# A change to a kernel

A Trainium2 kernel in raw Bass. Each change is traced through the code before it is run; then its result is given, and at the end why.

## The inputs

From the reference program:

~~~python
kernel_name = 'mk_decoder_preln_d1_seqx_r4_96f840'
~~~

The reference program's inputs, by name, type and shape:

~~~text
x: float32 [4, 512, 512]
itok_BxS_13_99985: int32 [4, 512]
ctx_2048: float32 [4, 512, 512]
L0_attn_Wr: float32 [512, 512]
L0_attn_br: float32 [512]
L0_attn_Wk: float32 [512, 512]
L0_attn_bk: float32 [512]
L0_attn_Wv: float32 [512, 512]
L0_attn_bv: float32 [512]
L0_attn_Wg: float32 [512, 512]
L0_attn_bg: float32 [512]
L0_attn_Wo: float32 [512, 512]
L0_attn_bo: float32 [512]
L0_attn_ln_g: float32 [512]
L0_attn_ln_b: float32 [512]
L0_attn_maa_k: float32 [512]
L0_attn_maa_v: float32 [512]
L0_attn_maa_r: float32 [512]
L0_attn_maa_g: float32 [512]
L0_attn_time_decay: float32 [32]
L0_attn_time_faaaa: float32 [32]
L0_ffn_w_fc: float32 [2048, 512]
L0_ffn_w_proj: float32 [512, 2048]
~~~

## The kernel

This version passes the check below. Parts that the changes do not touch are left out, as marked.

~~~python
from contextlib import ExitStack
import numpy as np
import concourse.bass as bass
from concourse import mybir
F32 = mybir.dt.float32
F32R = mybir.dt.float32r
I32 = mybir.dt.int32
I8 = mybir.dt.int8
U32 = mybir.dt.uint32
ALU = mybir.AluOpType
ACT = mybir.ActivationFunctionType
X = mybir.AxisListType.X
ds = bass.ds
P = 128
B, T, C = 4, 512, 512
# ... lines 16 to 18 left out
G = C // P
TT = T // P
NT = B * TT
E = 4
VOCAB = 25000
SLOT_TILES = NT + E
# ... lines 25 to 41 left out
def allocate(nc, ctx):
    k = Shared()
    def sb(name, shape, dt=F32):
        return ctx.enter_context(nc.sbuf_tensor(name, [P, *shape], dt))
    k.ident = sb("ident", [P])
# ... lines 47 to 58 left out
    k.expert = sb("expert", [SLOT_TILES], I32)
    k.W = [ctx.enter_context(nc.psum_tensor(f"work{i}", [P, 512], F32)) for i in range(4)]
    k.A = [ctx.enter_context(nc.psum_tensor(f"scores{i}", [P, 512], F32)) for i in range(4)]
# ... lines 62 to 66 left out
    k.y_sorted = dram("y_sorted", [SLOT_TILES * P, C])
    k.fc_deq = dram("fc_deq", [HID, C])
    k.proj_deq = dram("proj_deq", [C, HID])
# ... lines 70 to 72 left out
class Quant:
    D, ERR, Y, DEQ, PICK, STORED = 2, 2, 2, 1, 12, 16
    def __init__(self, nc, ctx):
        def sb(name, shape, dt=F32):
            return ctx.enter_context(nc.sbuf_tensor(name, [P, *shape], dt))
        self.nc = nc
        self.w = [sb(f"q_w{i}", [QB, BLK]) for i in range(2)]
        self.a = [sb(f"q_a{i}", [QB, BLK]) for i in range(2)]
        self.t = [sb(f"q_t{i}", [QB, BLK], I8) for i in range(2)]
        self.d = [sb(f"q_d{i}", [QB, BLK]) for i in range(2)]
        self.y = sb("q_y", [QB, BLK])
        self.err, self.cand = sb("q_err", [NS, QB]), sb("q_cand", [NS, QB])
        self.shrink = sb("q_shrink", [NS])
        self.base = [sb(f"q_base{i}", [QB]) for i in range(2)]
        self.rbase = [sb(f"q_rbase{i}", [QB]) for i in range(2)]
        self.amax, self.least, self.pick = sb("q_amax", [QB]), sb("q_least", [QB]), sb("q_pick", [QB])
        self.scale, self.rscale = sb("q_scale", [QB]), sb("q_rscale", [QB])
        self.top, self.off = sb("q_top", [1]), sb("q_off", [NS])
        def sem(name):
            return ctx.enter_context(nc.semaphore("q_" + name))
        self.w_loaded0, self.w_loaded1, self.stored, self.consts = sem("w_loaded0"), sem("w_loaded1"), sem("stored"), sem("consts")
        self.base_step, self.scaled, self.a_ready, self.t_ready = sem("base_step"), sem("scaled"), sem("a_ready"), sem("t_ready")
        self.d_ready, self.sq_ready, self.err_ready = sem("d_ready"), sem("sq_ready"), sem("err_ready")
        self.pick_step, self.y_ready, self.rounded, self.deq_ready = sem("pick_step"), sem("y_ready"), sem("rounded"), sem("deq_ready")
# ... lines 97 to 194 left out
def front(nc, k, q, a, wt, wo):
    ctx = ExitStack()
    with ctx:
        def sb(name, shape, dt=F32, p=P):
            return ctx.enter_context(nc.sbuf_tensor(name, [p, *shape], dt))
        def sem(name):
            return ctx.enter_context(nc.semaphore(name))
# ... lines 202 to 214 left out
        over, tiles = sb("over", [E, NT]), sb("tiles", [E])
# ... lines 216 to 223 left out
        xt = sb("x_in", [TT, C])
# ... lines 225 to 240 left out
        x_v = a["x"].rearrange("b (t p) c -> b p t c", p=P)
# ... lines 242 to 246 left out
        block = ctx.enter_context(nc.Block())
        @block.sync
        def _(sp):
# ... lines 250 to 259 left out
            def store(b, m):
                for oc in range(G):
                    sp.wait_ge(proj_done, 16 * b + 4 * m + oc + 1 + 8)
                    dst = k.rkvg[m, ds(b, 1), oc].rearrange("o p t -> p (o t)")
# ... lines 264 to 296 left out
        def _(pool):
# ... lines 298 to 350 left out
        def _(act):
            s = nc.scalar
            def weight_copies(lo, hi):
                for u in range(lo, hi):
                    w, ic = divmod(u, G)
                    dst = wo if w == 4 else wt[w]
# ... lines 357 to 404 left out
        def _(dve):
# ... lines 406 to 512 left out
        def _(pe):
# ... lines 514 to 528 left out
            def steps(b, script):
                for step, *arg in script:
# ... lines 531 to 542 left out
                    elif step == "proj":
                        m = arg[0]
                        pe.wait_ge(mixed, 16 * b + 4 * m + 4 + 16)
                        banks = (k.W, k.A)[m % 2]
# ... lines 547 to 554 left out
            pe.sem_inc(xT_filled, 4)
            pe.wait_ge(const_step, N_CONST)
            pe.wait_ge(eid_ready, 1)
            t.transpose(k.W[2][:, 0:NT], eid_row[:], k.ident[0:NT, 0:NT]).then_inc(small_mm, 1)
            pe.wait_ge(vecs_in, 16 * 10)
            t.transpose(k.W[3][:, 0:10 * G], vecs[:], k.ident[0:10 * G, 0:10 * G]).then_inc(small_mm, 1)
            pe.wait_ge(tot_ready, 1)
            t.matmul(k.W[1][:, 0:E], tri[:], tiles[:], start=True, stop=True).then_inc(small_mm, 1)
            t.matmul(k.W[1][:, E:2 * E], ones[:], tiles[:], start=True, stop=True).then_inc(small_mm, 1)
            pe.wait_ge(cols_ready, 1)
            t.matmul(k.W[0][:, 0:G], centre[:], k.cols[:, BV, :], start=True, stop=True).then_inc(small_mm, 1)
            steps(-1, PROJ_FIRST)
            pe.wait_ge(wt_done, WO)
            with pe.Fori(0, B - 1) as b:
# ... lines 569 to 573 left out
def order(text):
    steps = []
    for word in text.split():
        ahead = word.endswith("+")
        name = word.rstrip("+")
        kind = name.rstrip("0123456789_")
        steps.append((kind, [int(x) for x in name[len(kind):].split("_") if x], int(ahead)))
    return steps
SP_ORDER = order("""
    ld_rkv0+ ld_rm3 ld_rkv1+ ld_t0+ ld_rm0+ ld_rm1+ ld_g2 ld_g3 ld_rkv2+ st_t0 ld_rkv3+ ld_t1+ ld_rm2+ ld_g0+ ld_g1+ st_x
    st_t1 ld_x+
""")
POOL_ORDER = order("""
    xbias deq0 tobase0+ grid1 deq1 tobase1+ scat grid0+ left
""")
ACT_ORDER = order("""
    vbd0+ pos1_3 sqr1_2 ysq2 grstd1 kbd0+ kbd1+ pos1_4 grstd2 vn0+ sqr1_3 ysq3 pos1_5 grstd3 vbd1+ sqr1_4 mag0+ pos0_0+ uT0+
# ... lines 591 to 597 left out
    sums0_5+ gated0+ scan2+ rw3+ err1_1+ pick0+ scan3+ sums1_0+ err1_2+ sums1_1+ attm3_0+ attm3_1+ sums1_2+
""")
PE_ORDER = order("""
    sc3 var2 vT0+ y3 kT0+ var3 sc0+ u0+ kT1+ vT1+ sc1+ wo0 wo1 wo2 u1+ kT2+ wo3 y0+ vT2+ sc2+ kT3+ var0+ u2+ y1+ vT3+ var1+
# ... lines 602 to 608 stand in the diff
            return ctx.enter_context(nc.sbuf_tensor(name, [P, *shape], dt))
        def two(name, shape, dt=F32):
            return [sb(f"{name}{i}", shape, dt) for i in range(2)]
        def sem(name):
            return ctx.enter_context(nc.semaphore("at_" + name))
# ... lines 614 to 621 left out
        yg = sb("yg", [G, T])
        xb, h = sb("xb", [TT, C]), sb("h_rows", [TT, C])
        stats, mv, ln_var, rstd = sb("stats2", [TT, 6]), sb("mv2", [TT, 2]), sb("ln_var2", [TT]), sb("rstd2", [TT])
        slot_now = sb("slot_now", [TT], U32)
        pause, pause_p = sb("pause2", [1]), sb("pause_p", [1])
        loaded, gate_in = [sem(f"loaded{i}") for i in range(2)], [sem(f"gate_in{i}") for i in range(2)]
        rm_loaded, blank, passed = [sem(f"rm_loaded{i}") for i in range(2)], sem("blank"), sem("passed")
        kbd_ready, vbd_ready, rw_ready, scores_filled, attm_ready = sem("kbd_ready"), sem("vbd_ready"), sem("rw_ready"), sem("scores_filled"), sem("attm_ready")
        kn_filled, kn_ready, vn_filled, vn_ready = sem("kn_filled"), sem("kn_ready"), sem("vn_filled"), sem("vn_ready")
        u_filled, u_ready, scanned = sem("u_filled"), sem("u_ready"), sem("scanned")
        y_filled, yc_ready, sq_ready, var_filled, gvar_ln, grstd = sem("y_filled"), sem("yc_ready"), sem("sq_ready"), sem("var_filled"), sem("gvar_ln"), sem("grstd")
        zn_ready, gated = sem("zn_ready"), sem("gated")
# ... lines 634 to 636 left out
        x_v = a["x"].rearrange("b (t p) c -> b p t c", p=P)
# ... lines 638 to 641 left out
        block = ctx.enter_context(nc.Block())
        def done(eng, s, n):
            eng.wait_ge(s, n + EARLIER)
        def bank_of(kind, g, x=0):
# ... lines 646 to 656 left out
        @block.sync
        def _(sp):
            def step(_, b, kind, i):
                g = i[0] if i else 0
                U, p = 4 * b + g, g % 2
                if kind == "ld_rkv":
                    done(sp, kbd_ready, 2 * U - 2)
                    done(sp, vbd_ready, 2 * U - 2)
                    sp.sem_inc(passed, 1)
                    done(sp, rw_ready, U - 1)
                    for m in (1, 2, 0):
                        sp.dma_start(rkv[p][:, m, :], k.rkvg[m, ds(b, 1), g].rearrange("o p t -> p (o t)")).then_inc(loaded[p], 16)
                elif kind == "ld_rm":
                    done(sp, scores_filled, 4 * U - 4)
                    for j in range(4):
                        sp.dma_start(rm[p][32 * j:32 * j + 32, j].rearrange("p c t -> p (c t)"),
                                     k.rkvg[0, ds(b, 1), g, 32 * j:32 * j + 32].rearrange("o p t -> p (o t)")).then_inc(rm_loaded[p], 16)
                elif kind == "ld_g":
                    done(sp, gated, U - 1)
                    sp.dma_start(gate[p][:], k.rkvg[3, ds(b, 1), g].rearrange("o p t -> p (o t)")).then_inc(gate_in[p], 16)
                elif kind == "ld_t":
# ... lines 678 to 683 stand in the diff
                    sp.dma_start(xb[:], x_v[ds(b, 1)].rearrange("o p t c -> p (o t) c")).then_inc(x_loaded, 16)
                elif kind == "st_x":
                    done(sp, x1_ready, 4 * b + 4)
                    sp.sem_inc(passed, 1)
                    sp.dma_start(x1_v[ds(b, 1)].rearrange("o p t c -> p (o t) c"), xb[:]).then_inc(x1_stored, 16)
            sp.sem_inc(x1_stored, EARLIER)
# ... lines 690 to 693 left out
            sp.wait_ge(q.stored, 16 * 4 * B + q.STORED)
        @block.gpsimd
        def _(pool):
            g_ = nc.gpsimd
            def step(_, b, kind, i):
                n = N0 + 2 * b + (i[0] if i else 0)
                if kind == "tobase":
                    q.to_base(pool, n, i[0])
                elif kind == "grid":
                    q.to_grid(pool, n, i[0])
                elif kind == "deq":
                    q.from_grid(pool, n)
                elif kind == "xbias":
                    pool.wait_ge(x_loaded, 16 * b + 16)
                    g_.tensor_tensor(xb[:], xb[:], k.bo[:].unsqueeze(1).to_broadcast([P, TT, C]), ALU.add).then_inc(xb_ready, 1)
                elif kind == "scat":
                    g_.tensor_copy(slot_now[:], k.slot[:, ds(4 * b, 4)]).then_inc(slots_now, 1)
                    pool.wait_ge(slots_now, 5 * b + 1)
                    for t in range(TT):
                        done(pool, h_ready, 4 * b + t + 1)
                        if t:
                            pool.wait_ge(slots_now, 5 * b + t + 1)
                        g_.tensor_tensor(pause_p[:], k.eps[:, 0:1], k.eps[:, 0:1], ALU.mult).then_inc(slots_now, 1)
                        g_.indirect_dma_start(k.h_sorted[:, :], bass.IndirectOffsetOnAxis(slot_now[:, t:t + 1], 0),
                                              h[:, t, :], None).then_inc(scattered, 16)
                elif kind == "left":
                    pool.wait_ge(scattered, 64 * b + 64)
                    pool.sem_inc(rows_left, 1)
            pool.sem_inc(rows_left, EARLIER)
            program(pool, POOL_ORDER, step)
        @block.scalar
        def _(act):
# ... lines 726 to 783 left out
        def _(dve):
# ... lines 785 to 843 left out
                    v.tensor_tensor(xb[:, t, :], bank_of("wo", 0, t)[:], xb[:, t, :], ALU.add).then_inc(x1_ready, 1)
# ... lines 845 to 859 left out
        def _(pe):
            t_ = nc.tensor
# ... lines 862 to 867 left out
            def bank(body, kind, g, x=0):
                at = ring[(kind, g, x)]
                first, last = isinstance(body, int) and body < 0, isinstance(body, int) and body == B - 1
# ... lines 871 to 882 left out
            def step(body, b, kind, i):
# ... lines 884 to 917 left out
                elif kind == "y":
# ... lines 919 to 932 left out
                    m.then_inc(y_filled, 1)
                elif kind == "var":
                    w = bank(body, "var", g)
                    done(pe, sq_ready, U + 1)
                    t_.matmul(w[:], k.j16[:], sq[:], start=True, stop=True).then_inc(var_filled, 1)
                elif kind == "wo":
                    t = i[0]
                    done(pe, gated, 4 * b + 4)
                    w = bank(body, "wo", 0, t)
                    tok = slice(P * t, P * t + P)
                    for g in range(G):
                        m = t_.matmul(w[:], yg[:, g, tok], wo[:, g, :], start=(g == 0), stop=(g == G - 1))
                    m.then_inc(wo_filled, 1)
            program(pe, PE_ORDER, step)
def work_bank_uses():
    uses = []
    for kind, i, ahead in PE_ORDER:
        if kind in ("kT", "vT"):
            uses += [({"kT": "kn", "vT": "vn"}[kind], i[0], x, ahead) for x in range(2)]
        elif kind in ("u", "y", "var"):
            uses.append((kind, i[0], 0, ahead))
        elif kind == "wo":
            uses.append((kind, 0, i[0], ahead))
    assert len(uses) % 4 == 0
# ... lines 957 to 1016 stand in the diff
            return [ctx.enter_context(nc.sbuf_tensor(f"{name}{i}", [P, *shape], dt)) for i in range(2)]
        def sem(name):
            return ctx.enter_context(nc.semaphore("ex_" + name))
# ... lines 1020 to 1064 stand in the diff
                    t.matmul(bank[:], lh[:, c, :], wh, start=(c == 0), stop=False)
# ... lines 1066 to 1148 stand in the diff
            return ctx.enter_context(nc.sbuf_tensor("ff_" + name, [P, *shape], dt))
        def sem(name):
            return ctx.enter_context(nc.semaphore("ff_" + name))
        xs = [sb(f"x{i}", [FT, C]) for i in range(2)]
        yg = sb("y", [FT, C])
        hh, hl = sb("hT_hi", [4, FB], F32R), sb("hT_lo", [4, FB], F32R)
        rl, r2 = [sb(f"relu{i}", [FB]) for i in range(2)], [sb(f"r2_{i}", [FB]) for i in range(2)]
        rh, rlo = sb("rT_hi", [HC, FB], F32R), sb("rT_lo", [HC, FB], F32R)
        stats, mv, std, rstd = sb("stats", [FT, 6]), sb("mv", [FT, 2]), sb("std", [FT]), sb("rstd", [FT])
        slot_now, pause, pause_p = sb("slot_now", [FT], U32), sb("pause", [1]), sb("pause_p", [1])
        x_in, x_out = [sem(f"x_in{i}") for i in range(2)], [sem(f"x_out{i}") for i in range(2)]
        y_in, slots_now, x2_ready, stat_step, std_ready, rstd_ready, h_ready = (sem(n) for n in (
# ... lines 1161 to 1184 stand in the diff
                    sp.wait_ge(x_out[0], 16 * i + 16)
# ... lines 1186 to 1200 stand in the diff
                g_.tensor_copy(slot_now[:], k.slot[:, ds(FT * n, FT)] if not isinstance(n, int) else k.slot[:, FT * n:FT * n + FT]).then_inc(slots_now, 1)
                pool.wait_ge(slots_now, 2 * n + 1)
                g_.tensor_tensor(pause_p[:], k.eps[:, 0:1], k.eps[:, 0:1], ALU.mult).then_inc(slots_now, 1)
                for t in range(FT):
                    g_.indirect_dma_start(yg[:, t, :], None, k.y_sorted[:, :], bass.IndirectOffsetOnAxis(slot_now[:, t:t + 1], 0)).then_inc(y_in, 16)
                pool.wait_ge(y_in, 16 * FT * n + 16 * FT)
            gather(0)
            blocks(pool, lambda n, p, more: gather(n + 1) if more else None)
        @block.scalar
        def _(act):
            a_ = nc.scalar
            def std_of(n):
                act.wait_ge(stat_step, 5 * n + 5)
                a_.activation(std[:], mv[:, :, 1], ACT.Sqrt, bias=k.eps[:, 0:1]).then_inc(std_ready, 1)
            def hT_his(n):
                for t in range(FT):
                    act.wait_ge(hT_filled, 2 * n + t + 1 + 2)
                    a_.activation(hh[:, :, P * t:P * t + P], k.A[t][:].rearrange("p (c n) -> p c n", c=4), ACT.Copy).then_inc(hT_hi, 1)
            def hi(n, hc):
                act.wait_ge(r2_ready, HC * n + hc + 1 + 2)
# ... lines 1221 to 1227 stand in the diff
                    act.wait_ge(fc_filled, HC * n + hc + 1)
                    act.wait_ge(r2_ready, HC * n + hc + 1)
# ... lines 1230 to 1235 stand in the diff
                if more:
                    hT_his(n + 1)
            blocks(act, body)
        @block.vector
        def _(dve):
            v = nc.vector
            for s_, c_ in ((r2_ready, 2), (r2_lo, 2), (out_ready, 2)):
                dve.sem_inc(s_, c_)
            def ln(n, p, loads):
                dve.wait_ge(x_in[p], 16 * loads)
                dve.wait_ge(y_in, 16 * FT * n + 16 * FT)
                for t in range(FT):
                    v.tensor_tensor(xs[p][:, t, :], xs[p][:, t, :], yg[:, t, :], ALU.add).then_inc(x2_ready, 1)
                for t in range(FT):
                    dve.wait_ge(x2_ready, 2 * n + t + 1)
                    v.bn_stats(stats[:, t, :], xs[p][:, t, :]).then_inc(stat_step, 1)
                dve.wait_ge(stat_step, 5 * n + 2)
                v.memset(pause[:], 0.0).then_inc(stat_step, 1)
                for t in range(FT):
                    v.bn_aggr(mv[:, t, :], stats[:, t, :]).then_inc(stat_step, 1)
                dve.wait_ge(std_ready, n + 1)
                v.reciprocal(rstd[:], std[:]).then_inc(rstd_ready, 1)
                dve.wait_ge(rstd_ready, n + 1)
                for t in range(FT):
                    v.tensor_scalar(yg[:, t, :], xs[p][:, t, :], mv[:, t, 0:1], rstd[:, t:t + 1], ALU.subtract, ALU.mult).then_inc(h_ready, 1)
            def hT_los(n):
                for t in range(FT):
# ... lines 1263 to 1290 stand in the diff
            pe.sem_inc(relu_ready, 4)
            pe.sem_inc(r2_hi, 2)
            pe.sem_inc(pj_filled, 2)
            def transposed(n, first):
                for t in range(FT):
                    pe.wait_ge(h_ready, 2 * n + t + 1)
                    if not first:
                        pe.wait_ge(hT_lo, 2 * n - 2 + t + 1)
# ... lines 1299 to 1305 stand in the diff
                for hc in range(HC):
                    pe.wait_ge(relu_ready, HC * n + hc + 1)
                    w, o = k.W[hc % 4][:, 0:FB], slice(P * hc, P * hc + P)
                    for c in range(4):
                        t_.matmul(w, fc_hi[:, c, o], hh[:, c, :], start=(c == 0), stop=False)
# ... lines 1311 to 1318 stand in the diff
                    for hc in range(HC):
                        if t == 0:
                            pe.wait_ge(r2_lo, HC * n + hc + 1 + 2)
                        t_.matmul(k.A[2 + t][:], rh[:, hc, tok], pj_hi[:, hc, :], start=(hc == 0), stop=False)
                        t_.matmul(k.A[2 + t][:], rh[:, hc, tok], pj_lo[:, hc, :], start=False, stop=False)
                        m = t_.matmul(k.A[2 + t][:], rlo[:, hc, tok], pj_hi[:, hc, :], start=False, stop=(hc == HC - 1))
                    m.then_inc(pj_filled, 1)
            blocks(pe, body)
# ... lines 1327 to 1360 stand in the diff
    import numpy as _np
    import concourse.bacc as _bacc
    from concourse import mybir as _mybir
    from concourse.bass_utils import run_bass_kernel_spmd as _run
# ... lines 1365 to 1374 left out
~~~

## The check

Each version is built for the chip and then run in the instruction-level simulator with its race detector on. The run must end, and the outputs must be finite and agree with the reference within bounds. A version can fail by a data race, a semaphore race, a deadlock, NaN or inf, wrong values, a read of memory that it has not written, or a refusal by the build. The simulator fills memory that was never written with NaN and refuses most reads of bytes that still belong to an earlier tile.

## Change 1, to the kernel above

~~~diff
--- before.py
+++ after.py
@@ -602,7 +602,7 @@
     u3+ y2+
 """)
 EARLIER = 64
-def attention(nc, k, q, a, wo):
+def attention(nc, k, q, a, wo, raw, raw_in):
     ctx = ExitStack()
     with ctx:
         def sb(name, shape, dt=F32):
@@ -678,6 +678,9 @@
                     q.load(sp, w_v[ds(2 * b + g, 1)].rearrange("o p x -> p (o x)"), N0 + 2 * b + g, g)
                 elif kind == "st_t":
                     q.store(sp, deq_v[ds(2 * b + g, 1)].rearrange("o p x -> p (o x)"), N0 + 2 * b + g)
+                elif kind == "ld_c":
+                    dst = raw(12, 4) if isinstance(b, int) else raw(ds(4 * b, 4), None)
+                    sp.dma_start(raw(4 * b, 4), a["ctx"][b].rearrange("(f p) d -> p f d", p=P)).then_inc(raw_in, 16)
                 elif kind == "ld_x":
                     done(sp, h_ready, 4 * b)
                     done(sp, x1_stored, 16 * b)
@@ -957,60 +960,8 @@
     return uses
 bank_uses = work_bank_uses()
 ring = {u[:3]: i for i, u in enumerate(bank_uses)}
-class Transposed:
-    def __init__(self, nc, ctx, k, name, src, place, hi, lo):
-        self.nc, self.k, self.src, self.place, self.hi, self.lo = nc, k, src, place, hi, lo
-        self.nat = [ctx.enter_context(nc.sbuf_tensor(f"{name}_nat{u}", [P, 512], F32)) for u in range(4)]
-        self.loaded = [ctx.enter_context(nc.semaphore(f"{name}_loaded{u}")) for u in range(4)]
-        self.filled, self.hi_done, self.lo_done = (ctx.enter_context(nc.semaphore(f"{name}_{x}")) for x in ("filled", "hi_done", "lo_done"))
-    def sync(self, sp):
-        with sp.Fori(0, 4) as i:
-            for u in range(4):
-                sp.wait_ge(self.filled, 4 * i + u + 1)
-                sp.dma_start(self.nat[u][:], self.src(i, u)).then_inc(self.loaded[u], 16)
-    def tensor(self, pe, before):
-        pe.sem_inc(self.filled, 4)
-        if before:
-            pe.wait_ge(before.lo_done, 16 + 4)
-        with pe.Fori(0, 4) as i:
-            for u in range(4):
-                pe.wait_ge(self.loaded[u], 16 * i + 16)
-                pe.wait_ge(self.lo_done, 4 * i + u + 1)
-                for j in range(4):
-                    m = self.nc.tensor.transpose(self.k.W[u][:, P * j:P * j + P], self.nat[u][:, P * j:P * j + P], self.k.ident[:])
-                m.then_inc(self.filled, 1)
-    def scalar(self, act):
-        with act.Fori(0, 4) as i:
-            for u in range(4):
-                act.wait_ge(self.filled, 4 * i + u + 1 + 4)
-                self.nc.scalar.activation(self.place(self.hi, i, u), self.k.W[u][:].rearrange("p (c n) -> p c n", c=4),
-                                          ACT.Copy).then_inc(self.hi_done, 1)
-    def vector(self, dve):
-        dve.sem_inc(self.lo_done, 4)
-        with dve.Fori(0, 4) as i:
-            for u in range(4):
-                dve.wait_ge(self.hi_done, 4 * i + u + 1)
-                self.nc.vector.tensor_tensor(self.place(self.lo, i, u), self.k.W[u][:].rearrange("p (c n) -> p c n", c=4),
-                                             self.place(self.hi, i, u).bitcast(F32), ALU.subtract).then_inc(self.lo_done, 1)
-def transpose_weights(nc, jobs):
-    with nc.Block() as block:
-        @block.sync
-        def _(sp):
-            for job in jobs:
-                job.sync(sp)
-        @block.tensor
-        def _(pe):
-            for before, job in zip([None] + jobs, jobs):
-                job.tensor(pe, before)
-        @block.scalar
-        def _(act):
-            for job in jobs:
-                job.scalar(act)
-        @block.vector
-        def _(dve):
-            for job in jobs:
-                job.vector(dve)
-def experts(nc, k, at_hi, at_lo):
+USED_TILES = NT + E - 1
+def experts(nc, k, at_hi, at_lo, fc_hi, fc_lo, raw, raw_in, pj_in):
     ctx = ExitStack()
     with ctx:
         def two(name, shape, dt=F32):
@@ -1020,45 +971,58 @@
         hn, sg, gu, yo = two("ex_h", [C]), two("ex_silu", [C]), two("ex_gu", [C]), two("ex_y", [C])
         hh, hl, gh, gl = two("ex_hT_hi", [4, P], F32R), two("ex_hT_lo", [4, P], F32R), two("ex_guT_hi", [4, P], F32R), two("ex_guT_lo", [4, P], F32R)
         loaded, stored = [sem(f"loaded{i}") for i in range(2)], [sem(f"stored{i}") for i in range(2)]
+        fc_in = [sem(f"fc_in{i}") for i in range(4)]
+        at_filled, at_hi_ready, at_lo_ready = sem("at_filled"), sem("at_hi_ready"), sem("at_lo_ready")
+        fc_filled, fc_hi_ready, fc_lo_ready = sem("fc_filled"), sem("fc_hi_ready"), sem("fc_lo_ready")
         hT_filled, hT_hi, hT_lo, p_filled, silu_ready, gu_ready = sem("hT_filled"), sem("hT_hi"), sem("hT_lo"), sem("p_filled"), sem("silu_ready"), sem("gu_ready")
         guT_filled, guT_hi, guT_lo, y_filled, y_ready = sem("guT_filled"), sem("guT_hi"), sem("guT_lo"), sem("y_filled"), sem("y_ready")
-        hT_bank, p_bank, guT_bank, y_bank = k.W[0:2], k.W[2:4], k.A[0:2], k.A[2:4]
-        PAIRS = SLOT_TILES // 2
-        FREE = 2
+        hT_bank, p_bank, guT_bank, y_bank, fc_bank = k.W[0:2], k.W[2:4], k.A[0:2], k.A[2], k.A[3]
+        banks = [*k.W, *k.A]
         h_v = k.h_sorted.rearrange("(t p) d -> t p d", p=P)
         y_v = k.y_sorted.rearrange("(t p) d -> t p d", p=P)
-        def tile(v, n):
-            return v[n] if isinstance(n, int) else v[ds(n, 1)].rearrange("o p d -> p (o d)")
-        def pairs(eng, body):
-            with eng.Fori(0, PAIRS - 1) as i:
-                body(i, True)
-            body(PAIRS - 1, False)
+        fc_v = k.fc_deq.rearrange("(i u p) d -> i p u d", u=4, p=P)
+        pj_v = k.proj_deq.rearrange("(i p) (u x) -> i p u x", p=P, u=4)
+        tiles = range(USED_TILES)
+        def four(ap):
+            return ap[:].rearrange("p (c n) -> p c n", c=4)
+        def at_place(t, n):
+            i, u = n // 4, n % 4
+            return t[:, 4 * i:4 * i + 4, P * u:P * u + P]
+        def fc_place(t, n):
+            return t[:, :, P * n:P * n + P]
         block = ctx.enter_context(nc.Block())
         @block.sync
         def _(sp):
+            for n in range(2):
+                sp.dma_start(hn[n][:], h_v[n]).then_inc(loaded[n], 16)
+            for i in range(4):
+                sp.wait_ge(at_filled, 4 * i + 4)
+                sp.dma_start(raw(4 * i, 4), fc_v[i]).then_inc(fc_in[i], 16)
+            for n in tiles:
+                if n + 2 < USED_TILES:
+                    sp.wait_ge(hT_filled, n + 1)
+                    sp.dma_start(hn[n % 2][:], h_v[n + 2]).then_inc(loaded[n % 2], 16)
+                if n:
+                    sp.wait_ge(y_ready, n)
+                    sp.dma_start(y_v[n - 1], yo[(n - 1) % 2][:]).then_inc(stored[(n - 1) % 2], 16)
+                if n == NT:
+                    sp.wait_ge(fc_filled, 16)
+                    for u in range(4):
+                        sp.dma_start(raw(12 + u, 1), pj_v[0, :, u:u + 1]).then_inc(pj_in[u], 16)
+            n = USED_TILES
+            sp.wait_ge(y_ready, n)
+            sp.dma_start(y_v[n - 1], yo[(n - 1) % 2][:]).then_inc(stored[(n - 1) % 2], 16)
             for s in range(2):
-                sp.dma_start(hn[s][:], tile(h_v, s)).then_inc(loaded[s], 16)
-            def body(i, more):
-                for s in range(2):
-                    if more:
-                        sp.wait_ge(hT_filled, 2 * i + s + 1)
-                        sp.dma_start(hn[s][:], tile(h_v, 2 * i + 2 + s)).then_inc(loaded[s], 16)
-                for s in range(2):
-                    sp.wait_ge(y_ready, 2 * i + s + 1 + FREE)
-                    sp.dma_start(tile(y_v, 2 * i + s), yo[s][:]).then_inc(stored[s], 16)
-            pairs(sp, body)
-            for s in range(2):
-                sp.wait_ge(stored[s], 16 * PAIRS + 16)
+                sp.wait_ge(stored[s], 16 * ((n + 1 - s) // 2))
         @block.tensor
         def _(pe):
             t = nc.tensor
-            pe.sem_inc(guT_filled, FREE)
-            pe.sem_inc(y_filled, FREE)
             def transposed(done, bank, src):
                 for j in range(4):
                     m = t.transpose(bank[:, P * j:P * j + P], src[:, P * j:P * j + P], k.ident[:])
                 m.then_inc(done, 1)
-            def product(done, bank, lh, ll, e):
+            def product(done, bank, lh, ll, n):
+                e = pe.value_load(k.expert[0:1, n:n + 1], min_val=0, max_val=E - 1)
                 for c in range(4):
                     wh = at_hi[:, ds(4 * e + c, 1), :].rearrange("p o f -> p (o f)")
                     wl = at_lo[:, ds(4 * e + c, 1), :].rearrange("p o f -> p (o f)")
@@ -1066,83 +1030,112 @@
                     t.matmul(bank[:], lh[:, c, :], wl, start=False, stop=False)
                     m = t.matmul(bank[:], ll[:, c, :], wh, start=False, stop=(c == 3))
                 m.then_inc(done, 1)
-            for s in range(2):
-                pe.wait_ge(loaded[s], 16)
-                transposed(hT_filled, hT_bank[s], hn[s])
-            def body(i, more):
-                es = []
-                for s in range(2):
-                    es.append(pe.value_load(k.expert[0:1, ds(2 * i + s, 1)], min_val=0, max_val=E - 1))
-                    pe.wait_ge(hT_hi, 2 * i + s + 1)
-                    pe.wait_ge(hT_lo, 2 * i + s + 1)
-                    pe.wait_ge(gu_ready, 2 * i + s + 1)
-                    product(p_filled, p_bank[s], hh[s], hl[s], es[s])
-                if more:
-                    for s in range(2):
-                        pe.wait_ge(loaded[s], 16 * i + 32)
-                        transposed(hT_filled, hT_bank[s], hn[s])
-                for s in range(2):
-                    pe.wait_ge(gu_ready, 2 * i + s + 1 + FREE)
-                    pe.wait_ge(guT_lo, 2 * i + s + 1)
-                    transposed(guT_filled, guT_bank[s], gu[s])
-                for s in range(2):
-                    pe.wait_ge(guT_hi, 2 * i + s + 1)
-                    pe.wait_ge(guT_lo, 2 * i + s + 1 + FREE)
-                    pe.wait_ge(y_ready, 2 * i + s + 1)
-                    product(y_filled, y_bank[s], gh[s], gl[s], es[s])
-            pairs(pe, body)
+            def h_transposed(n):
+                pe.wait_ge(loaded[n % 2], 16 * (n // 2 + 1))
+                if n >= 2:
+                    pe.wait_ge(hT_lo, n - 1)
+                else:
+                    pe.wait_ge(at_lo_ready, 9 + n)
+                transposed(hT_filled, hT_bank[n % 2], hn[n % 2])
+            def second(n):
+                pe.wait_ge(guT_hi, n + 1)
+                pe.wait_ge(guT_lo, n + 1)
+                if n:
+                    pe.wait_ge(y_ready, n)
+                product(y_filled, y_bank, gh[n % 2], gl[n % 2], n)
+            pe.wait_ge(raw_in, 16 * E)
+            for u in range(16):
+                if u >= 8:
+                    pe.wait_ge(at_lo_ready, u - 7)
+                transposed(at_filled, banks[u % 8], raw(u, 1).rearrange("p o d -> p (o d)"))
+            h_transposed(0)
+            for n in tiles:
+                pe.wait_ge(hT_hi, n + 1)
+                pe.wait_ge(hT_lo, n + 1)
+                if n == 0:
+                    pe.wait_ge(at_lo_ready, 16)
+                if n >= 2:
+                    pe.wait_ge(gu_ready, n - 1)
+                product(p_filled, p_bank[n % 2], hh[n % 2], hl[n % 2], n)
+                if n + 1 < USED_TILES:
+                    h_transposed(n + 1)
+                if n < 16:
+                    pe.wait_ge(fc_in[n // 4], 16)
+                    if n:
+                        pe.wait_ge(fc_lo_ready, n)
+                    transposed(fc_filled, fc_bank, raw(n, 1).rearrange("p o d -> p (o d)"))
+                if n:
+                    second(n - 1)
+                pe.wait_ge(gu_ready, n + 1)
+                if n >= 2:
+                    pe.wait_ge(guT_lo, n - 1)
+                transposed(guT_filled, guT_bank[n % 2], gu[n % 2])
+            second(USED_TILES - 1)
         @block.scalar
         def _(act):
             a_ = nc.scalar
-            act.sem_inc(y_ready, FREE)
-            for s in range(2):
-                act.sem_inc(stored[s], 16)
-                act.wait_ge(hT_filled, s + 1)
-                a_.activation(hh[s][:], hT_bank[s][:].rearrange("p (c n) -> p c n", c=4), ACT.Copy).then_inc(hT_hi, 1)
-            def body(i, more):
-                for s in range(2):
-                    act.wait_ge(p_filled, 2 * i + s + 1)
-                    act.wait_ge(gu_ready, 2 * i + s + 1)
-                    a_.activation(sg[s][:], p_bank[s][:], ACT.Silu).then_inc(silu_ready, 1)
-                if more:
-                    for s in range(2):
-                        act.wait_ge(hT_filled, 2 * i + 2 + s + 1)
-                        a_.activation(hh[s][:], hT_bank[s][:].rearrange("p (c n) -> p c n", c=4), ACT.Copy).then_inc(hT_hi, 1)
-                for s in range(2):
-                    act.wait_ge(guT_filled, 2 * i + s + 1 + FREE)
-                    act.wait_ge(y_filled, 2 * i + s + 1)
-                    a_.activation(gh[s][:], guT_bank[s][:].rearrange("p (c n) -> p c n", c=4), ACT.Copy).then_inc(guT_hi, 1)
-                for s in range(2):
-                    act.wait_ge(y_filled, 2 * i + s + 1 + FREE)
-                    act.wait_ge(stored[s], 16 * i + 16)
-                    a_.activation(yo[s][:], y_bank[s][:], ACT.Copy).then_inc(y_ready, 1)
-            pairs(act, body)
+            def h_hi(n):
+                act.wait_ge(hT_filled, n + 1)
+                if n >= 2:
+                    act.wait_ge(p_filled, n - 1)
+                a_.activation(hh[n % 2][:], four(hT_bank[n % 2]), ACT.Copy).then_inc(hT_hi, 1)
+            def y_out(n):
+                act.wait_ge(y_filled, n + 1)
+                if n >= 2:
+                    act.wait_ge(stored[n % 2], 16 * (n // 2))
+                a_.activation(yo[n % 2][:], y_bank[:], ACT.Copy).then_inc(y_ready, 1)
+            a_.preload_act_table_set("silu_and_others")
+            for u in range(16):
+                act.wait_ge(at_filled, u + 1)
+                a_.activation(at_place(at_hi, u), four(banks[u % 8]), ACT.Copy).then_inc(at_hi_ready, 1)
+            h_hi(0)
+            for n in tiles:
+                act.wait_ge(p_filled, n + 1)
+                if n >= 2:
+                    act.wait_ge(gu_ready, n - 1)
+                a_.activation(sg[n % 2][:], p_bank[n % 2][:], ACT.Silu).then_inc(silu_ready, 1)
+                if n + 1 < USED_TILES:
+                    h_hi(n + 1)
+                if n < 16:
+                    act.wait_ge(fc_filled, n + 1)
+                    a_.activation(fc_place(fc_hi, n), four(fc_bank), ACT.Copy).then_inc(fc_hi_ready, 1)
+                if n:
+                    y_out(n - 1)
+                act.wait_ge(guT_filled, n + 1)
+                if n >= 2:
+                    act.wait_ge(y_filled, n - 1)
+                a_.activation(gh[n % 2][:], four(guT_bank[n % 2]), ACT.Copy).then_inc(guT_hi, 1)
+            y_out(USED_TILES - 1)
         @block.vector
         def _(dve):
             v = nc.vector
-            dve.sem_inc(gu_ready, FREE)
-            dve.sem_inc(guT_lo, FREE)
-            def lo_of(n, s):
+            def h_lo(n):
                 dve.wait_ge(hT_hi, n + 1)
-                v.tensor_tensor(hl[s][:], hT_bank[s][:].rearrange("p (c n) -> p c n", c=4), hh[s][:].bitcast(F32), ALU.subtract).then_inc(hT_lo, 1)
-            for s in range(2):
-                lo_of(s, s)
-            def body(i, more):
-                for s in range(2):
-                    dve.wait_ge(silu_ready, 2 * i + s + 1)
-                    dve.wait_ge(guT_filled, 2 * i + s + 1)
-                    v.tensor_tensor(gu[s][:], p_bank[s][:], sg[s][:], ALU.mult).then_inc(gu_ready, 1)
-                if more:
-                    for s in range(2):
-                        lo_of(2 * i + 2 + s, s)
-                for s in range(2):
-                    dve.wait_ge(guT_hi, 2 * i + s + 1)
-                    v.tensor_tensor(gl[s][:], guT_bank[s][:].rearrange("p (c n) -> p c n", c=4), gh[s][:].bitcast(F32), ALU.subtract).then_inc(guT_lo, 1)
-            pairs(dve, body)
+                if n >= 2:
+                    dve.wait_ge(p_filled, n - 1)
+                v.tensor_tensor(hl[n % 2][:], four(hT_bank[n % 2]), hh[n % 2][:].bitcast(F32), ALU.subtract).then_inc(hT_lo, 1)
+            for u in range(16):
+                dve.wait_ge(at_hi_ready, u + 1)
+                v.tensor_tensor(at_place(at_lo, u), four(banks[u % 8]), at_place(at_hi, u).bitcast(F32), ALU.subtract).then_inc(at_lo_ready, 1)
+            h_lo(0)
+            for n in tiles:
+                dve.wait_ge(silu_ready, n + 1)
+                if n >= 2:
+                    dve.wait_ge(guT_filled, n - 1)
+                v.tensor_tensor(gu[n % 2][:], p_bank[n % 2][:], sg[n % 2][:], ALU.mult).then_inc(gu_ready, 1)
+                if n + 1 < USED_TILES:
+                    h_lo(n + 1)
+                if n < 16:
+                    dve.wait_ge(fc_hi_ready, n + 1)
+                    v.tensor_tensor(fc_place(fc_lo, n), four(fc_bank), fc_place(fc_hi, n).bitcast(F32), ALU.subtract).then_inc(fc_lo_ready, 1)
+                dve.wait_ge(guT_hi, n + 1)
+                if n >= 2:
+                    dve.wait_ge(y_filled, n - 1)
+                v.tensor_tensor(gl[n % 2][:], four(guT_bank[n % 2]), gh[n % 2][:].bitcast(F32), ALU.subtract).then_inc(guT_lo, 1)
 FB = 256
 FT = FB // P
 NBLK = B * T // FB
-def ffn(nc, k, out, fc_hi, fc_lo, pj_hi, pj_lo):
+def ffn(nc, k, out, fc_hi, fc_lo, pj_hi, pj_lo, pj_raw, pj_in):
     ctx = ExitStack()
     with ctx:
         def sb(name, shape, dt=F32):
@@ -1161,24 +1154,35 @@
             "y_in", "slots_now", "x2_ready", "stat_step", "std_ready", "rstd_ready", "h_ready"))
         hT_filled, hT_hi, hT_lo, fc_filled, relu_ready, r2_ready, r2_hi, r2_lo, pj_filled, out_ready = (sem(n) for n in (
             "hT_filled", "hT_hi", "hT_lo", "fc_filled", "relu_ready", "r2_ready", "r2_hi", "r2_lo", "pj_filled", "out_ready"))
+        pt_filled, pt_hi, pt_lo = sem("pt_filled"), sem("pt_hi"), sem("pt_lo")
         x_v = k.x1.rearrange("(b t p) c -> b p t c", t=FT, p=P)
         o_v = out.rearrange("b t c -> (b t) c").rearrange("(b t p) c -> b p t c", t=FT, p=P)
+        pj_v = k.proj_deq.rearrange("(i p) (u x) -> i p u x", p=P, u=4)
         LN_AT = 6
+        EARLY = 8
+        pt_banks = [*k.W, k.A[2], k.A[3]]
+        def pt_bank(n):
+            return pt_banks[n % 4 if n < EARLY else 4 + n % 2]
+        def pt_place(t, n):
+            i, u = n // 4, n % 4
+            return t[:, 4 * u:4 * u + 4, P * i:P * i + P]
         def blk(v, n):
             return v[n] if isinstance(n, int) else v[ds(n, 1)].rearrange("o p t c -> p (o t) c")
         def blocks(eng, body):
+            body(0, 0, True)
             with eng.Fori(0, NBLK // 2 - 1) as i:
-                body(2 * i, 0, True)
                 body(2 * i + 1, 1, True)
-            body(NBLK - 2, 0, True)
+                body(2 * i + 2, 0, True)
             body(NBLK - 1, 1, False)
         block = ctx.enter_context(nc.Block())
         @block.sync
         def _(sp):
             sp.dma_start(xs[0][:], blk(x_v, 0)).then_inc(x_in[0], 16)
+            sp.dma_start(xs[1][:], blk(x_v, 1)).then_inc(x_in[1], 16)
+            for n in range(4, 16):
+                sp.wait_ge(pt_filled, n - 3)
+                sp.dma_start(pj_raw[:, n % 4:n % 4 + 1], pj_v[n // 4, :, n % 4:n % 4 + 1]).then_inc(pj_in[n % 4], 16)
             def pair(i, last):
-                sp.wait_ge(x_out[1], 16 * i + 16)
-                sp.dma_start(xs[1][:], blk(x_v, 2 * i + 1)).then_inc(x_in[1], 16)
                 sp.wait_ge(out_ready, 4 * i + 2 + 2)
                 sp.dma_start(blk(o_v, 2 * i), xs[0][:]).then_inc(x_out[0], 16)
                 if not last:
@@ -1186,15 +1190,17 @@
                     sp.dma_start(xs[0][:], blk(x_v, 2 * i + 2)).then_inc(x_in[0], 16)
                 sp.wait_ge(out_ready, 4 * i + 4 + 2)
                 sp.dma_start(blk(o_v, 2 * i + 1), xs[1][:]).then_inc(x_out[1], 16)
+                if not last:
+                    sp.wait_ge(x_out[1], 16 * i + 16)
+                    sp.dma_start(xs[1][:], blk(x_v, 2 * i + 3)).then_inc(x_in[1], 16)
             with sp.Fori(0, NBLK // 2 - 1) as i:
                 pair(i, False)
             pair(NBLK // 2 - 1, True)
             sp.wait_ge(x_out[0], 16 * (NBLK // 2))
-            sp.wait_ge(x_out[1], 16 * (NBLK // 2) + 16)
+            sp.wait_ge(x_out[1], 16 * (NBLK // 2))
         @block.gpsimd
         def _(pool):
             g_ = nc.gpsimd
-            pool.sem_inc(x_out[1], 16)
             pool.sem_inc(hT_filled, 2)
             def gather(n):
                 pool.wait_ge(hT_filled, 2 * n + 2)
@@ -1221,7 +1227,14 @@
                 if hc == 0:
                     act.wait_ge(pj_filled, 2 * n + 2)
                 a_.activation(rh[:, hc, :], r2[hc % 2][:], ACT.Copy).then_inc(r2_hi, 1)
+            def matrix_hi(n):
+                act.wait_ge(pt_filled, n + 1)
+                a_.activation(pt_place(pj_hi, n), pt_bank(n)[:].rearrange("p (c n) -> p c n", c=4), ACT.Copy).then_inc(pt_hi, 1)
+            for n in range(5):
+                matrix_hi(n)
             std_of(0)
+            for n in range(5, EARLY):
+                matrix_hi(n)
             hT_his(0)
             def body(n, p, more):
                 for hc in range(HC):
@@ -1230,6 +1243,8 @@
                     a_.activation(rl[hc % 2][:], k.W[hc % 4][:, 0:FB], ACT.Relu).then_inc(relu_ready, 1)
                     if hc:
                         hi(n, hc - 1)
+                    if isinstance(n, int) and n == 0 and hc % 2:
+                        matrix_hi(EARLY + hc // 2)
                     if more and hc == LN_AT:
                         std_of(n + 1)
                 hi(n, HC - 1)
@@ -1263,28 +1278,38 @@
                     dve.wait_ge(hT_hi, 2 * n + t + 1)
                     v.tensor_tensor(hl[:, :, P * t:P * t + P], k.A[t][:].rearrange("p (c n) -> p c n", c=4),
                                     hh[:, :, P * t:P * t + P].bitcast(F32), ALU.subtract).then_inc(hT_lo, 1)
+            def matrix_lo(n):
+                dve.wait_ge(pt_hi, n + 1)
+                v.tensor_tensor(pt_place(pj_lo, n), pt_bank(n)[:].rearrange("p (c n) -> p c n", c=4),
+                                pt_place(pj_hi, n).bitcast(F32), ALU.subtract).then_inc(pt_lo, 1)
+            for n in range(5):
+                matrix_lo(n)
             ln(0, 0, 1)
+            for n in range(5, EARLY):
+                matrix_lo(n)
             hT_los(0)
             def body(n, p, more, i):
                 for hc in range(HC):
                     if more and hc == LN_AT:
-                        ln(n + 1, 1 - p, i + 1 + p)
+                        ln(n + 1, 1 - p, i)
                     dve.wait_ge(relu_ready, HC * n + hc + 1 + 4)
                     dve.wait_ge(r2_hi, HC * n + hc + 1)
                     dve.wait_ge(r2_lo, HC * n + hc + 1)
                     v.tensor_tensor(r2[hc % 2][:], rl[hc % 2][:], rl[hc % 2][:], ALU.mult).then_inc(r2_ready, 1)
                     dve.wait_ge(r2_hi, HC * n + hc + 1 + 2)
                     v.tensor_tensor(rlo[:, hc, :], r2[hc % 2][:], rh[:, hc, :].bitcast(F32), ALU.subtract).then_inc(r2_lo, 1)
+                    if isinstance(n, int) and n == 0 and hc % 2:
+                        matrix_lo(EARLY + hc // 2)
                 if more:
                     hT_los(n + 1)
                 for t in range(FT):
                     dve.wait_ge(pj_filled, 2 * n + t + 1 + 2)
                     v.tensor_tensor(xs[p][:, t, :], k.A[2 + t][:], xs[p][:, t, :], ALU.add).then_inc(out_ready, 1)
+            body(0, 0, True, 1)
             with dve.Fori(0, NBLK // 2 - 1) as i:
-                body(2 * i, 0, True, i)
-                body(2 * i + 1, 1, True, i)
-            body(NBLK - 2, 0, True, NBLK // 2 - 1)
-            body(NBLK - 1, 1, False, NBLK // 2 - 1)
+                body(2 * i + 1, 1, True, i + 2)
+                body(2 * i + 2, 0, True, i + 2)
+            body(NBLK - 1, 1, False, 0)
         @block.tensor
         def _(pe):
             t_ = nc.tensor
@@ -1299,7 +1324,19 @@
                     for c in range(4):
                         m = t_.transpose(k.A[t][:, P * c:P * c + P], yg[:, t, P * c:P * c + P], k.ident[:])
                     m.then_inc(hT_filled, 1)
+            def matrix_transposed(n):
+                pe.wait_ge(pj_in[n % 4], 16 * (n // 4 + 1))
+                if 4 <= n < EARLY:
+                    pe.wait_ge(pt_lo, n - 3)
+                elif n >= EARLY + 2:
+                    pe.wait_ge(pt_lo, n - 1)
+                for c in range(4):
+                    m = t_.transpose(pt_bank(n)[:, P * c:P * c + P], pj_raw[:, n % 4, P * c:P * c + P], k.ident[:])
+                m.then_inc(pt_filled, 1)
+            for n in range(EARLY):
+                matrix_transposed(n)
             transposed(0, True)
+            pe.wait_ge(pt_lo, EARLY)
             def body(n, p, more):
                 pe.wait_ge(hT_hi, 2 * n + 2)
                 pe.wait_ge(hT_lo, 2 * n + 2)
@@ -1311,8 +1348,12 @@
                         t_.matmul(w, fc_hi[:, c, o], hl[:, c, :], start=False, stop=False)
                         m = t_.matmul(w, fc_lo[:, c, o], hh[:, c, :], start=False, stop=(c == 3))
                     m.then_inc(fc_filled, 1)
+                    if isinstance(n, int) and n == 0 and hc % 2:
+                        matrix_transposed(EARLY + hc // 2)
                 if more:
                     transposed(n + 1, False)
+                if isinstance(n, int) and n == 0:
+                    pe.wait_ge(pt_lo, 16)
                 for t in range(FT):
                     pe.wait_ge(out_ready, 2 * n + t + 1)
                     tok = slice(P * t, P * t + P)
@@ -1327,34 +1368,27 @@
 def decoder_block(nc, a, out):
     with ExitStack() as ctx:
         k = allocate(nc, ctx)
+        raw_in = ctx.enter_context(nc.semaphore("raw_in"))
+        pj_in = [ctx.enter_context(nc.semaphore(f"pj_in{i}")) for i in range(4)]
         with ExitStack() as part:
             wo = part.enter_context(nc.sbuf_tensor("wo", [P, G, C], F32))
             q = Quant(nc, part)
             with ExitStack() as proj:
                 wt = [proj.enter_context(nc.sbuf_tensor(f"wt{m}", [P, G, C], F32)) for m in range(4)]
                 front(nc, k, q, a, wt, wo)
-            attention(nc, k, q, a, wo)
+            raw_a = ctx.enter_context(nc.sbuf_tensor("raw_a", [P, 4, 512], F32, side="right"))
+            raw_b = ExitStack()
+            raw_12 = raw_b.enter_context(nc.sbuf_tensor("raw_b", [P, 12, 512], F32, side="right"))
+            def raw(n, count):
+                return raw_12[:, n:n + count] if n < 12 else raw_a[:, n - 12:n - 12 + count]
+            attention(nc, k, q, a, wo, raw, raw_in)
         with ExitStack() as part:
             fc_hi, fc_lo = (part.enter_context(nc.sbuf_tensor(n, [P, 4, HID], F32R)) for n in ("fc_hi", "fc_lo"))
-            with ExitStack() as ex:
+            with raw_b, ExitStack() as ex:
                 at_hi, at_lo = (ex.enter_context(nc.sbuf_tensor(n, [P, 4 * E, 512], F32R)) for n in ("at_hi", "at_lo"))
-                ctx_v = a["ctx"].rearrange("e (f p) d -> e f p d", p=P)
-                fc_v = k.fc_deq.rearrange("(i u p) d -> i u p d", u=4, p=P)
-                with ExitStack() as tr:
-                    jobs = [
-                        Transposed(nc, tr, k, "at", lambda i, u: ctx_v[ds(i, 1), u].rearrange("o p d -> p (o d)"),
-                                   lambda t, i, u: t[:, ds(4 * i, 4), P * u:P * u + P], at_hi, at_lo),
-                        Transposed(nc, tr, k, "fc", lambda i, u: fc_v[ds(i, 1), u].rearrange("o p d -> p (o d)"),
-                                   lambda t, i, u: t[:, :, ds(4 * P * i + P * u, P)], fc_hi, fc_lo),
-                    ]
-                    transpose_weights(nc, jobs)
-                experts(nc, k, at_hi, at_lo)
+                experts(nc, k, at_hi, at_lo, fc_hi, fc_lo, raw, raw_in, pj_in)
             pj_hi, pj_lo = (part.enter_context(nc.sbuf_tensor(n, [P, HC, C], F32R)) for n in ("pj_hi", "pj_lo"))
-            pj_v = k.proj_deq.rearrange("(i p) (u x) -> i u p x", p=P, u=4)
-            with ExitStack() as tr:
-                transpose_weights(nc, [Transposed(nc, tr, k, "pj", lambda i, u: pj_v[ds(i, 1), u].rearrange("o p d -> p (o d)"),
-                                                  lambda t, i, u: t[:, 4 * u:4 * u + 4, ds(P * i, P)], pj_hi, pj_lo)])
-            ffn(nc, k, out, fc_hi, fc_lo, pj_hi, pj_lo)
+            ffn(nc, k, out, fc_hi, fc_lo, pj_hi, pj_lo, raw_a, pj_in)
 _NAMES = {"x": "x", "tok": "itok_BxS_13_99985", "ctx": "ctx_2048", "w_fc": "L0_ffn_w_fc", "w_proj": "L0_ffn_w_proj"}
 _NAMES |= {n: "L0_attn_" + n for n in ("Wr", "Wk", "Wv", "Wg", "Wo", "bo", "time_decay", "time_faaaa", *VEC_NAMES)}
 def kernel(**inputs):
~~~

### Trace

1. The diff, hunk by hunk:
 - `attention` takes `raw, raw_in`. Its SP `step` gains a branch for `ld_c`: a DMA from `a["ctx"][b]` into `raw(4 * b, 4)`, incrementing `raw_in` by 16.
 - Class `Transposed` and `transpose_weights` go; `USED_TILES = NT + E - 1`.
 - `experts` is unrolled over 19 tiles. It transposes ctx (16 units, eight banks, `at_filled`/`at_hi_ready`/`at_lo_ready`) and fc (16 units, bank `k.A[3]`, `fc_in`/`fc_filled`/`fc_hi_ready`/`fc_lo_ready`). `y_bank` becomes the single `k.A[2]`. SP loads four proj units into `raw(12..15)` on `pj_in`.
 - `ffn` transposes proj inside (`pt_filled`, `pt_hi`, `pt_lo`, six banks), peels block 0, and loads `xs[1]` early; the `x_out[1]` credit goes.
 - `decoder_block` adds `raw_in`, `pj_in`, and `raw_a` (8 KiB) and `raw_b` (24 KiB) on the right side.

2. Who writes ctx into `raw`? Formerly `Transposed.sync` loaded `ctx_v` through `sp.dma_start(self.nat[u][:], self.src(i, u))`. That block is removed. The only new load of `a["ctx"]` is in `elif kind == "ld_c":`, so it executes only if a step of kind `ld_c` is dispatched.

3. Which kinds does SP dispatch? `order` splits a text into words and strips trailing digits and underscores to get the kind. The printed `SP_ORDER` is complete: `ld_rkv0+ ld_rm3 ld_rkv1+ ld_t0+ ld_rm0+ ld_rm1+ ld_g2 ld_g3 ld_rkv2+ st_t0 ld_rkv3+ ld_t1+ ld_rm2+ ld_g0+ ld_g1+ st_x st_t1 ld_x+`. Its kinds are `ld_rkv`, `ld_rm`, `ld_t`, `ld_g`, `st_t`, `st_x`, `ld_x`. No word gives `ld_c`. The first hunk starts at line 602 and `SP_ORDER` lies above it, so the diff does not extend it.

4. Could an unseen line issue the load? Lines 690 to 693, after `sp.sem_inc(x1_stored, EARLIER)`, are left out. No hunk touches them, and they belong to code in which neither `raw` nor `raw_in` existed. The passing code has no `ld_c` branch, so an unchanged call has no reason to pass that kind. In `experts` SP loads `hn`, `raw` from `fc_v`, and `pj_v`; none of these is ctx. `raw_in` is incremented only in the unreached branch. Its value on entry to `experts` is therefore 0.

5. What waits on it? PE in `experts` begins with `pe.wait_ge(raw_in, 16 * E)`, which is 64 with E = 4. Four loads of 16 were meant to meet it. With 0 loads the wait is never met. Tracing the other engines from there:
 - SP issues `hn[0]` and `hn[1]`, then `sp.wait_ge(at_filled, 4 * i + 4)` at i = 0 needs 4; `at_filled` comes only from PE's transposes, after its wait.
 - ACT, after the table preload, waits `at_filled` 1.
 - DVE waits `at_hi_ready` 1, which ACT would give.
 All four stop at their first step, with no increment outstanding but the two `loaded` ones, which nobody reaches.

6. Does the dead branch itself fail when traced? `dst = raw(12, 4) if isinstance(b, int) else raw(ds(4 * b, 4), None)` would compare a slice object with 12 for a loop variable, and `a["ctx"][b]` would index by it. Neither is evaluated, since the kind never matches. The branch raises nothing at build.

7. Does the build refuse for space first? In `experts`, per partition: fc pair 64 KiB taking HID = 2048 (consistent with 16 fc units of 128 rows), at pair 64, raw 32, `hn`/`sg`/`gu`/`yo` 16, the four transposed pairs 16: 192 KiB before the shared tensors. The Trainium skill (SBUF page) gives about 208 KiB usable, leaving about 16 KiB. The shared list is partly left out, so the total cannot be formed. In `ffn`, 64 + 64 + `raw_a` 8 + `xs` 8 + `yg` 4 + `hh`/`hl` 8 + relu pairs 4 + `rh`/`rlo` 32 is also 192 KiB plus small ones; the earlier version held 184 KiB there. Attention adds 32 KiB to a sum with left-out terms. No printed line shows an overflow. Release order holds: `with raw_b, ExitStack() as ex` closes `ex`, then `raw_b`, while `raw_a`, allocated before it, stays in `ctx`.

8. Remaining `experts` waits, had it started. ctx unit u = 8 reuses `banks[0]` after `at_lo_ready` 1, the last reader of unit 0. `h_transposed(0)` uses W[0], last held by unit 8, and waits 9; n = 1 waits 10 for W[1]. `product(0)` waits 16, covering the other banks. `second(n)` on the single `k.A[2]` waits `y_ready` n. fc in `k.A[3]` waits `fc_lo_ready` n. The last tile is 18. At n = 16 SP waits `fc_filled` 16 before overwriting `raw(12..15)`. These counts close.

9. The tile reduction: 16 full tiles' worth of tokens over four experts need at most 16 + 3 = 19 tiles, so `USED_TILES` = 19 covers the used slots.

10. `ffn`, briefly. NBLK = 8, so the loop makes three trips. Block 0 does `ln(1, 1, 1)`; trip 0 does `ln(2, 0, 2)` and `ln(3, 1, 2)`; trip 2 ends with `ln(7, 1, 4)`. Loads match. Units 4 to 7 reuse W after `pt_lo` n - 3; unit 10 reuses A[2] after `pt_lo` 9; block 0's proj waits 16. `pj_in[u]` reaches 16 in `experts`, then 32, 48, 64 from SP. No cycle appears.

11. Ranking. The missing dispatch of `ld_c` stops `experts` on every schedule, before any read of unwritten `raw`, because `pe.wait_ge(raw_in, 16 * E)` guards those reads. Space or a builder objection is the only thing that could come earlier, and nothing printed shows one. The forecast is a hang at PE's first wait in `experts`.

Verdict before the run: it deadlocks (chance of passing: 3 in 100).

### Result

The version deadlocked.

~~~text
DeadlockException: Deadlock detected!
simulate(): machine quiescent with 64 timeline(s) still parked — deadlock:
  core 0 I-4971: parked on SemWait { wait: SyncWait { sync_type: semaphore, id: 205, ant_name: Some("ex_at_filled"), wait_mode: sem_ge_imm, wait_value: Some(4), wait_reg: None }, receive_overhead_ns: 0 }
  core 0 I-5060: parked on SemWait { wait: SyncWait { sync_type: semaphore, id: 100, ant_name: Some("raw_in"), wait_mode: sem_ge_imm, wait_value: Some(64), wait_reg: None }, receive_overhead_ns: 29 }
~~~

## Trying a fix

Steps 2 to 5 already found it. The message's `raw_in` wait for 64 is PE's `16 * E`; its `ex_at_filled` wait for 4 is SP's behind that. A repair must issue four ctx loads; static ones after `x1_stored`'s increment also avoid the branch's slice error from step 6.

~~~diff
--- before.py
+++ after.py
@@ -679,7 +679,4 @@
                 elif kind == "st_t":
                     q.store(sp, deq_v[ds(2 * b + g, 1)].rearrange("o p x -> p (o x)"), N0 + 2 * b + g)
-                elif kind == "ld_c":
-                    dst = raw(12, 4) if isinstance(b, int) else raw(ds(4 * b, 4), None)
-                    sp.dma_start(raw(4 * b, 4), a["ctx"][b].rearrange("(f p) d -> p f d", p=P)).then_inc(raw_in, 16)
                 elif kind == "ld_x":
                     done(sp, h_ready, 4 * b)
@@ -691,4 +688,6 @@
                     sp.dma_start(x1_v[ds(b, 1)].rearrange("o p t c -> p (o t) c"), xb[:]).then_inc(x1_stored, 16)
             sp.sem_inc(x1_stored, EARLIER)
+            for e in range(E):
+                sp.dma_start(raw(4 * e, 4), a["ctx"][e].rearrange("(f p) d -> p f d", p=P)).then_inc(raw_in, 16)
             sp.wait_ge(blank, 2)
             program(sp, SP_ORDER, step)
~~~

Four static loads fill `raw` units 0 to 15 and bring `raw_in` to exactly 64, so PE passes its first wait only after all have landed. No space is added, and the failing version already reached the simulator. The risks are an outstanding access from `front` to bytes that `raw` reuses, and a fault in `experts` or `ffn` that the hang hid. Their printed counts close, so a pass is likely. Chance of passing: 83 in 100.

The patched version passed the check.

The run confirms that four ctx loads meet PE's `raw_in` wait, and that `experts` and `ffn` then complete; the patched version was not run on a chip. The patch cures the fault and adds no wait. It keeps the prefetch during `attention`, but gives up loading one ctx entry per body through `step`: all four are issued at the start of SP's program. The pass does not prove the two hunks separately.

## Why change 1 failed

A wait whose increments are never issued cannot end; the rule comes from the code and the message. Before the change `Transposed.sync` issued the ctx loads itself, with no order string to dispatch them, and PE waited on `loaded`, which those loads incremented. A chip would hang too: the Trainium skill (Debugging Trainium Hangs) names unsatisfiable semaphore waits as a cause of hangs.

The trace in hindsight. The forecast was right. Steps 3 and 5 decided it, and both hold. Step 4 leaned on left-out lines (690 to 693) for the absence of another load; the result settles it as far as the wait goes, as `raw_in` never reached 64. It also settles step 7's space doubt for the build, since the version reached simulation. The failing run did not exercise the waits in steps 8 and 10; the patched version ran through them and passed. Step 9 did not note that `ffn` still gathers from all of `k.y_sorted`, whose last tile `experts` no longer writes; the patched version keeps that source whole and passed.

To carry over. When a step-table program gains a new step kind, check that a word of its order string dispatches it, and count the increments against the wait that depends on them.
